# A change to a kernel

A Trainium2 kernel in raw Bass. Each change is traced through the code before it is run; then its result is given, and at the end why.

## The inputs

The reference program's inputs, by name, type and shape:

~~~text
L0_attn_x: float32 [8, 512, 128]
L0_attn_qkv_w: float32 [384, 128]
L0_attn_out_w: float32 [128, 128]
L0_attn_hex_w: float32 [6, 128]
L0_attn_hamming_lambda_logit: float32 []
L0_attn_q6_w: float32 [6, 128]
L0_attn_transforms: float32 [7, 6, 6]
L0_attn_transform_weights: float32 [16, 7]
L0_attn_scale_logit: float32 []
L0_attn_sips_alpha: float32 [1]
L0_attn_sips_beta: float32 [1]
L0_ffn_W_r: float32 [128, 128]
L0_ffn_W_k: float32 [128, 128]
L0_ffn_W_v: float32 [128, 128]
L0_ffn_mu_r: float32 [128]
L0_ffn_mu_k: float32 [128]
~~~

## The kernel

This version passes the check below. Parts that the changes do not touch are left out, as marked.

~~~python
from contextlib import ExitStack
import concourse.bass as bass
from concourse import mybir
from concourse.alu_op_type import AluOpType as ALU
ACT = mybir.ActivationFunctionType
# ... lines 6 to 25 stand in the diff
PAIRS = QUADS * PAIRS_PER_QUAD
LAST_OF_GROUP = [1, 1, 3, 3, 4]
PAIR_BUFFERS = 10
PSUM_PAIRS = 3
# ... lines 30 to 39 stand in the diff
    for t in range(PAIRS):
        uses += PREP_UNITS.get(t, []) if prep else []
        uses += POST_UNITS.get(t, []) if post else []
    return uses
class Side:
    def __init__(self, batches):
        self.last = batches - 1
        self.prologue = ["xT", "q", "k", "F", "G", "v"]
        self.first = period_uses(False, True)
# ... lines 49 to 64 left out
    def through(self, b, use):
        act = use in ACT_UNITS
        uses = self.uses(b)
        return self.start(b, act) + self.of(uses[:uses.index(use) + 1], act)
# ... lines 69 to 75 left out
        last = (self.uses(b - 1) if isinstance(b, int) else self.steady)[-1]
        assert last not in ACT_UNITS
        return False, self.start(b, False)
def build(nc, x, qkv_w, out_w, hex_w, lam_logit, q6_w, transforms, transform_weights, scale_logit,
          alpha, beta, w_r, w_k, w_v, mu_r, mu_k, out):
    B, T, D = x.shape
    H, NT = transform_weights.shape
    NB = hex_w.shape[0]
# ... lines 84 to 94 stand in the diff
        def sb(name, shape, dt=F32):
            return ctx.enter_context(nc.sbuf_tensor(name, shape, dt))
        def sem(name):
            return ctx.enter_context(nc.semaphore(name))
        raw = ctx.enter_context(nc.psum_tensor("raw", [P, PSUM_PAIRS, 1024], F32))
        side_bank = ctx.enter_context(nc.psum_tensor("side_bank", [P, 512], F32))
        sums = ctx.enter_context(nc.psum_tensor("sums", [P, 512], F32))
        ident = sb("ident", [P, P])
# ... lines 103 to 110 left out
        lat_map = sb("lat_map", [P, P])
        scal = sb("scal", [P, 4])
        tanhs = sb("tanhs", [P, 2])
        cols = sb("cols", [P, 8])
        mu = sb("mu", [P, 2])
        mu_prev = sb("mu_prev", [P, 2])
        tr_sb = sb("tr_sb", [NT, NB * NB])
        tw = sb("tw", [H, NT])
        tw_max = sb("tw_max", [H, 1])
        tw_exp = sb("tw_exp", [H, NT])
# ... lines 121 to 147 stand in the diff
        attnT = sb("attnT", [P, T])
        res = sb("res", [P, JB, D])
# ... lines 150 to 155 left out
        x1T = sb("x1T", [P, 1 + T])
        gated = sb("gated", [P, JB, D])
# ... lines 158 to 169 stand in the diff
        s_pool0 = sem("pool_setup")
        s_tanhs, s_twexp = sem("logit_tanhs"), sem("tw_exp_made")
# ... lines 172 to 178 stand in the diff
        scores_done = sem("scores_done")
        exp_done = sem("exp_done")
        mask_done = sem("mask_done")
        pv_done = sem("pv_done")
        sums_read = sem("sums_read")
        dve_unit = sem("dve_unit")
        act_unit = sem("act_unit")
# ... lines 186 to 198 stand in the diff
        bn_done, aggr_done = sem("bn_done"), sem("aggr_done")
        eps_done, rstd_done = sem("eps_done"), sem("rstd_done")
        centred = sem("centred")
        norm_done = sem("norm_done")
# ... lines 203 to 220 left out
        def pair_units(t):
            quad, p = divmod(t, PAIRS_PER_QUAD)
            if p < 2:
# ... lines 224 to 230 stand in the diff
        def pair_probs(t):
            return probs[:, t % PAIR_BUFFERS]
        def lagged(b, t, lag):
            return (b, t - lag) if t >= lag else (b - 1, t - lag + PAIRS)
        def stand_alone(eng):
            eng.sem_inc(passed, 1)
        @block.sync
        def _(sp):
# ... lines 239 to 340 stand in the diff
                if post:
                    store(b - 1)
            def store(n):
                sp.wait_ge(norm_done, 2 * (n + 1))
                stand_alone(sp)
# ... lines 346 to 352 stand in the diff
                period(i + 1, 0, True, True)
            period(B - 1, 1, True, False)
            for half, (_, bs, _) in enumerate(HALVES):
# ... lines 356 to 358 left out
        @block.tensor
# ... lines 360 to 402 stand in the diff
                pe.wait_ge(mask_done, PAIRS * b + last_of_group(t) + 1)
                if t == 0:
                    pe.wait_ge(dve_freed, side_units.through(b - 1, "v"))
                if t == PAIRS // 2 or (t == 0 and not (isinstance(b, int) and b == 0)):
# ... lines 407 to 417 stand in the diff
                              values[par][:, jb, 4 * quad + r, :], rhs, start=(s == 0 and p == 0),
                              stop=(s == 1 and p == PAIRS_PER_QUAD - 1), skip_group_check=True)
# ... lines 420 to 424 left out
            def four_transposes(o, src):
# ... lines 426 to 432 stand in the diff
                if use == "F" and isinstance(b, int) and b < 0:
                    pe.wait_ge(dve_freed, side_units.through(b, "xT"))
                elif before:
                    pe.wait_ge(act_freed if before[0] else dve_freed, before[1])
                done = act_unit if use in ACT_UNITS else dve_unit
# ... lines 438 to 443 left out
                elif use == "F":
                    last = mm(o, w_fT[:], xT[:])
                elif use == "v":
# ... lines 447 to 453 stand in the diff
                    last = four_transposes(o, lambda n: sums_sb[:, k, n * P:(n + 1) * P])
                elif use == "aT":
                    pe.wait_ge(dve_freed, side_units.through(b, "oT1"))
# ... lines 457 to 476 left out
            def values_of(b, par, step):
                for t in range(PAIRS):
                    if VALUES_STEPS[t] == step:
# ... lines 480 to 502 stand in the diff
                return last
# ... lines 504 to 510 stand in the diff
                side(-1, use)
            pe.wait_ge(s_dve0, DVE0_TW)
# ... lines 513 to 525 stand in the diff
            pe.wait_ge(s_zero, 2)
            transposed(raw[:, 2], [wo_perm] + [w_nat[:, n, :] for n in (4, 5, 6)]).then_inc(s_wT, 1)
# ... lines 528 to 578 left out
        def _(act):
            def tanh(b, t):
                act.wait_ge(raw_ready, PAIRS * b + t + 1)
                if not (isinstance(b, int) and b == 0 and t < PAIR_BUFFERS):
                    act.wait_ge(pv_done, PAIRS * b + last_of_group(t) - PAIR_BUFFERS + 1)
                nc.scalar.activation(pair_probs(t), raw[:, t % PSUM_PAIRS, :].rearrange("p (u i) -> p u i", u=2),
                                     ACT.Tanh).then_inc(tanh_done, 1)
# ... lines 586 to 600 stand in the diff
                    ins = nc.scalar.activation(r_tanh[:].rearrange("p n c -> p (n c)"), o, ACT.Tanh, scale=0.5)
                ins.then_inc(act_freed, 1)
# ... lines 603 to 612 stand in the diff
                    act.dma_start(x_nat[:], x[b + 1].rearrange("(n p) c -> p n c", p=P)).then_inc(x_in, 16)
                for t in range(PAIRS):
# ... lines 615 to 621 stand in the diff
            nc.scalar.activation(tw_exp[:], tw[:], ACT.Exp, bias=tw_max[:], scale=1.0 / TEMP,
# ... lines 623 to 630 stand in the diff
                period(i + 1, 0, True, True)
# ... lines 632 to 651 left out
        def _(pool):
# ... lines 653 to 663 left out
            def mask(b, t):
# ... lines 665 to 669 left out
                pool.wait_ge(exp_done, PAIRS * b + t + 1)
                stand_alone(pool)
                for v in blocks:
# ... lines 673 to 686 stand in the diff
                stand_alone(pool)
                nc.gpsimd.tensor_scalar(var_eps[:], mean_var[:, :, 1], LN_EPS, None, ALU.add).then_inc(eps_done, 1)
                pool.wait_ge(eps_done, m + 1)
                nc.gpsimd.tensor_tensor(rstd[:], var_eps[:], minus_half[:], ALU.pow).then_inc(rstd_done, 1)
            def norm(n, which):
# ... lines 692 to 696 left out
                nc.gpsimd.tensor_tensor(dst[:], dst[:], rstd[:].unsqueeze(2).broadcast_to([P, JB, D]),
                                        ALU.mult).then_inc(norm_done, 1)
# ... lines 699 to 718 stand in the diff
                period(i + 1, 0, True, True)
# ... lines 720 to 733 left out
        def _(dve):
            made = [0]
            def link(ins):
                made[0] += 1
                ins.then_inc(s_dve0, 1)
                dve.wait_ge(s_dve0, made[0])
            def mark(value):
                assert made[0] == value, (made[0], value)
# ... lines 742 to 749 left out
            def unit(b, use):
                dve.wait_ge(dve_unit, side_units.through(b, use))
                return side_place(b, use)
            def x_out(n):
                v.tensor_copy(xT[:], unit(n - 1, "xT")).then_inc(dve_freed, 1)
# ... lines 755 to 778 stand in the diff
                    dve.wait_ge(s_pool0, 3 + 4)
                else:
                    dve.wait_ge(pv_done, PAIRS * (n - 1))
                for s in range(2):
                    dst = values[parity[0]][:].rearrange("p j (k s r) m -> p (j k) s r m", k=2, s=2)
                    src = o.rearrange("p (j s r d) -> p j s r d", s=2, r=4, d=HD)
# ... lines 785 to 791 stand in the diff
            def normalise(n, k):
                o = unit(n + 1, f"oT{k}").rearrange("p (n q m) -> p n q m", n=JB, m=NP)
                v.reciprocal(den_inv[:, k], o[:, :, :, HD]).then_inc(den_done, 1)
# ... lines 795 to 817 left out
            def x1_out(n):
                v.tensor_copy(x1T[:, 1:1 + T], unit(n + 1, "x1T")).then_inc(dve_freed, 1)
            def gate(n):
                o = unit(n + 1, "kv").rearrange("p (n c) -> p n c", n=JB)
# ... lines 822 to 830 stand in the diff
            def period(b, par, post, prep):
                parity[0] = 1 - par
                for t in range(PAIRS):
# ... lines 834 to 837 left out
                    if t >= BIAS_LAG or post:
                        main(*lagged(b, t, BIAS_LAG))
                    for stage, *a in PREP.get(t, []) if prep else []:
# ... lines 841 to 870 stand in the diff
            dve.wait_ge(s_small, 16 * 5)
            link(v.tensor_reduce(tw_sum[:], tw[:], AX.X, ALU.max))
# ... lines 873 to 926 stand in the diff
            for k in range(2):
                for s in range(2):
                    src = w_nat[:, 3, :].rearrange("p (k s r d) -> p k s r d", k=2, s=2, r=4)[:, k, s]
# ... lines 930 to 935 left out
            for n, w in enumerate((w_r_mix, w_k_mix)):
                src = raw[:, 2, (n + 1) * P:(n + 2) * P]
# ... lines 938 to 1020 left out
~~~

## The check

Each version is built for the chip and then run in the instruction-level simulator with its race detector on. The run must end, and the outputs must be finite and agree with the reference within bounds. A version can fail by a data race, a semaphore race, a deadlock, NaN or inf, wrong values, a read of memory that it has not written, or a refusal by the build. The simulator fills memory that was never written with NaN and refuses most reads of bytes that still belong to an earlier tile. The race detector takes semaphore waits and drains, with what follows from them, as order. Queue order serves between TensorE's matmuls and transposes, except in the row-tile case below; on another engine it does not order a compute instruction's write after an earlier compute instruction's read, whatever the distance. It also counts as data races, when nothing orders them, two engines on one PSUM bank and 32-partition quadrant, reads included; two matmuls from different row tiles of one tiling mode into one bank and quadrant; and two Pool instructions in which different Q7 cores both read or both write the same 16 partitions, the cores being counted from each operand's start partition. A wait on an engine's compute instruction covers its earlier compute instructions. Most reads of SBUF or PSUM bytes last written under another tensor's name are refused, padding included.

## Change 1, to the kernel above

~~~diff
--- before.py
+++ after.py
@@ -6,20 +6,19 @@
 AX = mybir.AxisListType
 F32 = mybir.dt.float32
 BF16 = mybir.dt.bfloat16
-DVE0_ONES = 1
-DVE0_BETA = 6
-DVE0_WEIGHTS = 10
-DVE0_TWMAX = 12
-DVE0_TW = 17
-DVE0_TWT = 18
-DVE0_LATTICE = 19
-DVE0_ABS = 20
-DVE0_SHIFT = 30
-DVE0_END = 37
+DVE0_BETA = 7
+DVE0_WEIGHTS = 11
+DVE0_TWMAX = 13
+DVE0_TW = 18
+DVE0_TWT = 19
+DVE0_LATTICE = 20
+DVE0_ABS = 22
+DVE0_SHIFT = 27
+DVE0_END = 34
 P = 128
-LEVELS = 3
 LN_EPS = 1e-5
 SAFE_SCORE = 75.0
+ROW_OF_ONES = 30.0
 TEMP = 0.5
 QUADS = 4
 PAIRS_PER_QUAD = 5
@@ -30,10 +29,9 @@
 BIAS_LAG = 1
 EXP_LAG = 3
 VALUES_STEPS = [6, 7, 7, 9, 11, 11, 12, 13, 14, 15, 16, 18, 19, 19, 19, 20, 20, 24, 25, 25]
-Q, K, J, G = range(4)
+Q, K, G = range(3)
 PREP_UNITS = {0: ["xT"], 1: ["F"], 2: ["q"], 3: ["G"], 5: ["k"], 6: ["v"]}
 POST_UNITS = {4: ["oT0"], 7: ["oT1"], 9: ["aT"], 11: ["y"], 14: ["x1T"], 16: ["kk"], 17: ["rr"], 18: ["kv"]}
-AHEAD_FIRST = [2, 3, 4, 7, 9, 18]
 ACT_UNITS = {"F", "kk", "rr"}
 def period_uses(post, prep):
     uses = []
@@ -84,11 +82,12 @@
     HD = D // H
     JB = T // P
     assert D == P and H == 4 * QUADS and JB == 4 and B % 2 == 0
-    QK_ROWS = LEVELS * LEVELS * HD
-    LAT_ROWS = LEVELS * LEVELS * NB
-    SHIFT_ROW = 2 * LAT_ROWS
-    BIAS_ROWS = SHIFT_ROW + LEVELS
-    HEX_J, HEX_I = 32, 96
+    GROUPS = H // 2
+    FEATS = 2 * NB
+    BIAS = FEATS + 1
+    ROW = 32
+    AT_J = 2 * ROW
+    LAT = NB * H
     NP = HD * 2
     side_units = Side(B)
     with ExitStack() as ctx:
@@ -121,27 +120,19 @@
         tw_sum = sb("tw_sum", [H, 1])
         tw_inv = sb("tw_inv", [H, 1])
         twT = sb("twT", [NT, H])
-        lat_abs = sb("lat_abs", [NB, H])
-        shift_col = sb("shift_col", [P, LEVELS, 1], BF16)
-        shift_f = sb("shift_f", [P, 2])
+        lat_abs = sb("lat_abs", [P, H])
         minus_half = sb("minus_half", [P, JB])
-        q_stack = [sb(f"q_stack{n}", [QK_ROWS, H * T], BF16) for n in range(2)]
-        k_stack = [sb(f"k_stack{n}", [QK_ROWS, H * T], BF16) for n in range(2)]
-        i_stack = [sb(f"i_stack{n}", [BIAS_ROWS, H * T], BF16) for n in range(2)]
-        j_stack = [sb(f"j_stack{n}", [BIAS_ROWS, T], BF16) for n in range(2)]
+        i_side = [sb(f"i_side{n}", [P, GROUPS * T]) for n in range(2)]
+        j_side = [sb(f"j_side{n}", [P, GROUPS * T]) for n in range(2)]
         values = [sb(f"values{n}", [P, JB, H, 32]) for n in range(2)]
         probs = sb("probs", [P, PAIR_BUFFERS, 2, T])
         w_nat = probs[:, 9].rearrange("p u (n c) -> p (u n) c", c=P)
         wo_perm = probs[:, 8, 0, 0:P]
         ones = probs[:, 8, 1, :]
-        ones_rows = probs[0:H, 7].rearrange("p u i -> p (u i)").bitcast(BF16)[:, 0:LEVELS * T]
-        shift_row = probs[0:1, 6].rearrange("p u i -> p (u i)").bitcast(BF16)[:, 0:LEVELS * T] \
-            .rearrange("p (l i) -> p l i", l=LEVELS)
+        shift_row = probs[0:1, 6, 0, 0:T]
         x_nat = sb("x_nat", [P, JB, D])
         xT = sb("xT", [P, T])
-        feats = sb("feats", [P, T])
-        whole = sb("whole", [P, 4, T])
-        parts = sb("parts", [P, 4, LEVELS, T], BF16)
+        whole = sb("whole", [P, 3, T])
         x_res = sb("x_res", [P, JB, D])
         sums_sb = sb("sums_sb", [P, 2, T])
         den_inv = sb("den_inv", [P, 2, JB, H // 2])
@@ -158,12 +149,6 @@
         k_act = sb("k_act", [P, T])
         r_tanh = sb("r_tanh", [P, JB, D])
         final = sb("final", [P, JB, D])
-        q_rows = nc.dram_tensor("q_rows", [LEVELS, LEVELS, P, T], BF16, kind="Internal").ap()
-        k_rows = nc.dram_tensor("k_rows", [LEVELS, LEVELS, P, T], BF16, kind="Internal").ap()
-        j_rows = nc.dram_tensor("j_rows", [LEVELS, P, T], BF16, kind="Internal").ap()
-        lattice_i = nc.dram_tensor("lattice_i", [LEVELS, LEVELS, NB * H, T], BF16, kind="Internal").ap()
-        hamming_i = nc.dram_tensor("hamming_i", [LEVELS, LEVELS, NB, T], BF16, kind="Internal").ap()
-        ones_dram = nc.dram_tensor("ones_dram", [H, LEVELS * T], BF16, kind="Internal").ap()
         s_w, s_wf, s_w_late = sem("w_in"), sem("feature_w_in"), sem("late_w_in")
         s_beta, s_small, s_ident, s_zero = sem("beta_in"), sem("small_in"), sem("ident_made"), sem("zeroed")
         s_wT = sem("w_transposed")
@@ -172,7 +157,7 @@
         s_dve0 = sem("dve_setup")
         s_twT, s_lat, s_bound = sem("tw_transposed"), sem("lattice_product"), sem("bound_product")
         s_consts = sem("consts_made")
-        s_ones_d, s_const_rows = sem("ones_in_dram"), sem("const_rows_in")
+        s_const_rows = sem("const_rows_in")
         raw_ready = sem("raw_ready")
         tanh_done = sem("tanh_done")
         bias_ready = sem("bias_ready")
@@ -186,13 +171,8 @@
         dve_freed = sem("dve_freed")
         act_freed = sem("act_freed")
         x_in = sem("x_in")
-        hi_done, mid_done = [sem(f"hi_done{n}") for n in range(4)], [sem(f"mid_done{n}") for n in range(4)]
-        rest_done, lo_done = [sem(f"rest_done{n}") for n in range(4)], [sem(f"lo_done{n}") for n in range(4)]
-        SCR_DMAS = [LEVELS, LEVELS, 1, 2 * LEVELS]
-        scr_in = [sem(f"scratch_in{n}") for n in range(4)]
-        STACK_DMAS = [1, 1, 2, 2]
-        stack_in = [sem(f"stack_in{n}") for n in range(4)]
-        first_qk, first_g, second_in = sem("first_qk_in"), sem("first_g_in"), sem("second_in")
+        LOADS = [2, 2, 4]
+        loaded = [sem(f"{name}_rows_in") for name in ("q", "k", "bias")]
         xres_in = sem("xres_in")
         den_done, attn_done = sem("den_done"), sem("attn_done")
         res_done = sem("res_done")
@@ -224,7 +204,7 @@
                 return [[(4 * quad + r, 0, 0, T)] for r in (2 * p, 2 * p + 1)]
             if p < 4:
                 return [[(4 * quad + r, 1, 0, 3 * P), (4 * quad + r, 3, 3 * P, P)] for r in (2 * p - 4, 2 * p - 3)]
-            return [[(4 * quad + r, 2, (r % 2) * 2 * P, 2 * P) for r in (2 * u, 2 * u + 1)] for u in range(2)]
+            return [[(4 * quad + r, 2, (r // 2) * 2 * P, 2 * P) for r in (u, u + 2)] for u in range(2)]
         def last_of_group(t):
             quad, p = divmod(t, PAIRS_PER_QUAD)
             return quad * PAIRS_PER_QUAD + LAST_OF_GROUP[p]
@@ -239,102 +219,61 @@
             sp.dma_start(x_nat[:], x[0].rearrange("(n p) c -> p n c", p=P)).then_inc(x_in, 16)
             sp.dma_start(w_nat[:, 0:3, :], qkv_w.rearrange("(t p) c -> p t c", p=P)).then_inc(s_w, 16)
             sp.wait_ge(s_zero, 1)
-            for at, w in ((0, q6_w), (HEX_J, hex_w)):
-                sp.dma_start(w_nat[at:at + LEVELS * NB, 7, :],
-                             w.unsqueeze(0).broadcast_to([LEVELS, NB, D])).then_inc(s_wf, 16)
-            sp.dma_start(w_nat[HEX_I:HEX_I + NB, 7, :], hex_w).then_inc(s_wf, 16)
+            for r in range(2):
+                for at, w in ((AT_J + ROW * r, q6_w), (AT_J + ROW * r + NB, hex_w)):
+                    sp.dma_start(w_nat[at:at + NB, 7, :], w).then_inc(s_wf, 16)
             sp.dma_start(scal[:, 3:4], beta.partition_broadcast(P)).then_inc(s_beta, 16)
             for n, s in enumerate((lam_logit, scale_logit, alpha)):
                 sp.dma_start(scal[:, n:n + 1], s.partition_broadcast(P)).then_inc(s_small, 16)
             sp.dma_start(tw[:], transform_weights).then_inc(s_small, 16)
             sp.dma_start(tr_sb[:], transforms.rearrange("t d e -> t (d e)")).then_inc(s_small, 16)
-            sp.wait_ge(s_dve0, DVE0_ONES)
-            sp.dma_start(ones_dram, ones_rows).then_inc(s_ones_d, 16)
-            for n, w in enumerate((out_w, w_r, w_k, w_v)):
-                sp.dma_start(w_nat[:, 3 + n, :], w).then_inc(s_w_late, 16)
-            sp.dma_start(mu[:, 0:1], mu_r.rearrange("(p a) -> p a", a=1)).then_inc(s_w_late, 16)
-            sp.dma_start(mu[:, 1:2], mu_k.rearrange("(p a) -> p a", a=1)).then_inc(s_w_late, 16)
-            sp.wait_ge(s_ones_d, 16)
-            for n in range(2):
-                sp.dma_start(i_stack[n][SHIFT_ROW:BIAS_ROWS, :],
-                             ones_dram.rearrange("h (l i) -> l h i", l=LEVELS)).then_inc(s_const_rows, 16)
-            def to_dram(kind):
-                done = scr_in[kind]
-                if kind == J:
-                    sp.dma_start(j_rows.rearrange("l p i -> p l i"), parts[:, J]).then_inc(done, 16)
-                    return
-                for copy in range(LEVELS):
-                    if kind == Q:
-                        sp.dma_start(q_rows[copy].rearrange("l p i -> p l i"), parts[:, Q]).then_inc(done, 16)
-                    elif kind == K:
-                        sp.dma_start(k_rows[:, copy].rearrange("l p i -> p l i"), parts[:, K]).then_inc(done, 16)
+            def late_weights():
+                for n, w in enumerate((out_w, w_r, w_k, w_v)):
+                    sp.dma_start(w_nat[:, 3 + n, :], w).then_inc(s_w_late, 16)
+                sp.dma_start(mu[:, 0:1], mu_r.rearrange("(p a) -> p a", a=1)).then_inc(s_w_late, 16)
+                sp.dma_start(mu[:, 1:2], mu_k.rearrange("(p a) -> p a", a=1)).then_inc(s_w_late, 16)
+            def load(kind, par):
+                for r in range(2):
+                    if kind == G:
+                        at = AT_J + ROW * r
+                        sp.dma_start(i_side[par][at:at + NB, :].rearrange("e (g i) -> e g i", i=T),
+                                     whole[r * LAT // 2:(r + 1) * LAT // 2, G, :]).then_inc(loaded[G], 16)
+                        sp.dma_start(i_side[par][at + NB:at + FEATS, :].rearrange("e (g i) -> e g i", i=T),
+                                     whole[LAT:LAT + NB, G, :].unsqueeze(1).broadcast_to([NB, GROUPS, T])
+                                     ).then_inc(loaded[G], 16)
                     else:
-                        sp.dma_start(lattice_i[copy].rearrange("l p i -> p l i"),
-                                     parts[0:NB * H, G]).then_inc(done, 16)
-                        sp.dma_start(hamming_i[copy].rearrange("l p i -> p l i"),
-                                     parts[HEX_I:HEX_I + NB, G]).then_inc(done, 16)
-            def load_stack(kind, par, ready, heads=(0, H)):
-                first, n = heads[0] * T, (heads[1] - heads[0]) * T
-                if kind in (Q, K):
-                    src = (q_rows if kind == Q else k_rows).rearrange("a b (d h) i -> (a b d) (h i)", h=H)
-                    sp.dma_start((q_stack if kind == Q else k_stack)[par][:, first:first + n],
-                                 src[:, first:first + n]).then_inc(ready, 16)
-                if kind == J:
-                    for at, row in ((0, 0), (LAT_ROWS, HEX_J)):
-                        sp.dma_start(j_stack[par][at:at + LAT_ROWS, :],
-                                     j_rows[:, row:row + LEVELS * NB, :]).then_inc(ready, 16)
-                if kind == G:
-                    sp.dma_start(i_stack[par][0:LAT_ROWS, first:first + n],
-                                 lattice_i.rearrange("a l (e h) i -> (a l e) (h i)", h=H)[:, first:first + n]
-                                 ).then_inc(ready, 16)
-                    sp.dma_start(i_stack[par][LAT_ROWS:SHIFT_ROW, first:first + n].rearrange("e (h i) -> e h i", i=T),
-                                 hamming_i.rearrange("a l e i -> (a l e) i").unsqueeze(1)
-                                 .broadcast_to([LAT_ROWS, n // T, T])).then_inc(ready, 16)
-            def stacks(n, par):
-                if isinstance(n, int) and n == 1:
-                    sp.wait_ge(first_qk, 16 * (STACK_DMAS[Q] + STACK_DMAS[K]))
-                    sp.wait_ge(first_g, 16 * STACK_DMAS[G])
-                    sp.wait_ge(second_in, 16 * (STACK_DMAS[Q] + STACK_DMAS[K] + STACK_DMAS[G]))
+                        side = (i_side if kind == Q else j_side)[par]
+                        sp.dma_start(side[ROW * r:ROW * r + HD, :].rearrange("d (g i) -> d g i", i=T),
+                                     whole[r * P // 2:(r + 1) * P // 2, kind, :]).then_inc(loaded[kind], 16)
+            def operands(n, par):
                 if not (isinstance(n, int) and n < 2):
                     sp.wait_ge(raw_ready, PAIRS * (n - 1))
                     stand_alone(sp)
                     sp.wait_ge(bias_ready, PAIRS * (n - 1))
                     stand_alone(sp)
-                for kind in (J, G, Q, K):
-                    sp.wait_ge(lo_done[kind], n + 1)
+                for kind, use in ((Q, "q"), (G, "G"), (K, "k")):
+                    sp.wait_ge(dve_freed, side_units.through(n - 1, use))
                     stand_alone(sp)
-                    sp.wait_ge(stack_in[kind], 16 * STACK_DMAS[kind] * n)
-                    to_dram(kind)
-                    sp.wait_ge(scr_in[kind], 16 * SCR_DMAS[kind] * (n + 1))
-                    load_stack(kind, par, stack_in[kind])
-            def first_stacks():
-                for kind in (Q, K):
-                    sp.wait_ge(lo_done[kind], 1)
-                    to_dram(kind)
-                for kind in (Q, K):
-                    sp.wait_ge(scr_in[kind], 16 * SCR_DMAS[kind])
-                    load_stack(kind, 0, first_qk, (0, 4))
-                for kind in (J, G):
-                    sp.wait_ge(lo_done[kind], 1)
-                    to_dram(kind)
-                sp.wait_ge(scr_in[J], 16 * SCR_DMAS[J])
-                load_stack(J, 0, stack_in[J])
-                sp.wait_ge(scr_in[G], 16 * SCR_DMAS[G])
-                load_stack(G, 0, first_g, (0, 4))
+                    load(kind, par)
+            def first_operands():
+                for kind, use in ((Q, "q"), (K, "k"), (G, "G")):
+                    sp.wait_ge(dve_freed, side_units.through(-1, use))
+                    load(kind, 0)
+                    if kind == K:
+                        late_weights()
                 sp.wait_ge(s_consts, 1)
                 for n in range(2):
-                    sp.dma_start(j_stack[n][SHIFT_ROW:BIAS_ROWS, :], shift_row).then_inc(s_const_rows, 16)
-                for kind in (Q, K, G):
-                    load_stack(kind, 0, second_in, (4, 8))
-                for kind in (Q, K, G):
-                    load_stack(kind, 0, stack_in[kind], (8, H))
+                    for r in range(2):
+                        at = AT_J + ROW * r + FEATS
+                        sp.dma_start(i_side[n][at:at + 1, :].rearrange("e (g i) -> e g i", i=T),
+                                     shift_row.unsqueeze(1).broadcast_to([1, GROUPS, T])).then_inc(s_const_rows, 16)
             def period(b, par, post, prep):
                 if post:
                     sp.wait_ge(dve_freed, side_units.start(b, False))
                     stand_alone(sp)
                     sp.dma_start(x_res[:], x[b - 1].rearrange("(n p) c -> p n c", p=P)).then_inc(xres_in, 16)
                 if prep:
-                    stacks(b + 1, 1 - par)
+                    operands(b + 1, 1 - par)
                 if post and not prep:
                     sp.wait_ge(dve_freed, side_units.through(b, "y"))
                     sp.dma_start(x_res[:], x[b].rearrange("(n p) c -> p n c", p=P)).then_inc(xres_in, 16)
@@ -346,7 +285,7 @@
                 sp.dma_start(out[n].rearrange("(n p) c -> p n c", p=P), final[:]).then_inc(stored, 16)
                 sp.wait_ge(stored, 16 * (n + 1))
                 stand_alone(sp)
-            first_stacks()
+            first_operands()
             period(0, 0, False, True)
             with sp.Fori(1, B - 2, 2) as i:
                 period(i, 1, True, True)
@@ -360,43 +299,63 @@
         def _(pe):
             def mm(o, lhsT, rhs, start=True, stop=True, **kw):
                 return nc.tensor.matmul(o, lhsT, rhs, start=start, stop=stop, **kw)
-            def scores(b, par, t):
+            def scores_wait(b, t):
                 first = isinstance(b, int) and b == 0
-                if first and t == 0:
-                    pe.wait_ge(first_qk, 16 * (STACK_DMAS[Q] + STACK_DMAS[K]))
-                elif first and t == PAIRS_PER_QUAD:
-                    pe.wait_ge(second_in, 16 * (STACK_DMAS[Q] + STACK_DMAS[K] + STACK_DMAS[G]))
-                elif t == (2 * PAIRS_PER_QUAD if first else 0):
-                    pe.wait_ge(stack_in[Q], 16 * STACK_DMAS[Q] * (b + 1))
-                    pe.wait_ge(stack_in[K], 16 * STACK_DMAS[K] * (b + 1))
+                if t == 0:
+                    pe.wait_ge(loaded[Q], 16 * LOADS[Q] * (b + 1))
+                    pe.wait_ge(loaded[K], 16 * LOADS[K] * (b + 1))
                 if first and t < PSUM_PAIRS:
                     pe.wait_ge(s_dve0, DVE0_END if t else DVE0_WEIGHTS)
                 else:
                     before = t - PSUM_PAIRS if t >= PSUM_PAIRS else \
                         max(o for o in range(PAIRS) if o % PSUM_PAIRS == t) - PAIRS
                     pe.wait_ge(scores_done, PAIRS * b + before + 1)
-                for u, bank in enumerate(pair_units(t)):
-                    for h, jb, at, n in bank:
-                        last = mm(raw[:, t % PSUM_PAIRS, 512 * u + at:512 * u + at + n],
-                                  k_stack[par][:, h * T + jb * P:h * T + (jb + 1) * P],
-                                  q_stack[par][:, h * T + jb * P:(h + 1) * T])
+            def biases_wait(b, t):
+                if t == 0:
+                    pe.wait_ge(loaded[G], 16 * LOADS[G] * (b + 1))
+                    pe.wait_ge(act_freed, side_units.through(b - 1, "F"))
+                if isinstance(b, int) and b == 0 and t == 0:
+                    pe.wait_ge(s_const_rows, 16 * 4)
+                pe.wait_ge(tanh_done, PAIRS * b + t + 1)
+            def score(par, t, u, n):
+                h, jb, at, width = pair_units(t)[u][n]
+                r, g = ROW * (h % 2), h // 2
+                return mm(raw[:, t % PSUM_PAIRS, 512 * u + at:512 * u + at + width],
+                          j_side[par][r:r + HD, g * T + jb * P:g * T + (jb + 1) * P],
+                          i_side[par][r:r + HD, g * T + jb * P:(g + 1) * T])
+            def bias(par, t, u, n):
+                h, jb, at, width = pair_units(t)[u][n]
+                r, g = AT_J + ROW * (h % 2), h // 2
+                return mm(raw[:, t % PSUM_PAIRS, 512 * u + at:512 * u + at + width],
+                          j_side[par][r:r + BIAS, jb * P:(jb + 1) * P],
+                          i_side[par][r:r + BIAS, g * T + jb * P:(g + 1) * T])
+            def pieces(t):
+                return len(pair_units(t)[0])
+            def scores(b, par, t):
+                scores_wait(b, t)
+                for n in range(pieces(t)):
+                    for u in range(2):
+                        last = score(par, t, u, n)
                 last.then_inc(raw_ready, 1)
             def biases(b, par, t):
-                first = isinstance(b, int) and b == 0
-                if t == 0:
-                    pe.wait_ge(stack_in[J], 16 * STACK_DMAS[J] * (b + 1))
-                if first and t == 0:
-                    pe.wait_ge(first_g, 16 * STACK_DMAS[G])
-                    pe.wait_ge(s_const_rows, 16 * 4)
-                elif t == (2 * PAIRS_PER_QUAD if first else 0):
-                    pe.wait_ge(stack_in[G], 16 * STACK_DMAS[G] * (b + 1))
-                pe.wait_ge(tanh_done, PAIRS * b + t + 1)
-                for u, bank in enumerate(pair_units(t)):
-                    for h, jb, at, n in bank:
-                        last = mm(raw[:, t % PSUM_PAIRS, 512 * u + at:512 * u + at + n],
-                                  j_stack[par][:, jb * P:(jb + 1) * P],
-                                  i_stack[par][:, h * T + jb * P:(h + 1) * T])
+                biases_wait(b, t)
+                for n in range(pieces(t)):
+                    for u in range(2):
+                        last = bias(par, t, u, n)
                 last.then_inc(bias_ready, 1)
+            def both(b, par, t, next_b, next_par, next_t):
+                biases_wait(b, t)
+                scores_wait(next_b, next_t)
+                for n in range(max(pieces(t), pieces(next_t))):
+                    for u in range(2):
+                        if n < pieces(t):
+                            last_bias = bias(par, t, u, n)
+                            if (n, u) == (pieces(t) - 1, 1):
+                                last_bias.then_inc(bias_ready, 1)
+                        if n < pieces(next_t):
+                            last = score(next_par, next_t, u, n)
+                            if (n, u) == (pieces(next_t) - 1, 1):
+                                last.then_inc(raw_ready, 1)
             def weighted(b, par, t):
                 quad, p = divmod(t, PAIRS_PER_QUAD)
                 k, s = divmod(quad, 2)
@@ -407,11 +366,11 @@
                     pe.wait_ge(sums_read, 2 * b + k)
                 first_pair = last_of_group(t) - (1 if p < 4 else 0)
                 def head(r, a, z):
-                    return pair_probs(first_pair + (r // 2 if p < 4 else 0))[:, r % 2 if p < 4 else r // 2, a:z]
+                    return pair_probs(first_pair + (r // 2 if p < 4 else 0))[:, r % 2, a:z]
                 jb, first, cols_of = [
                     (0, 0, lambda r: head(r, 0, T // 2)), (0, T // 2, lambda r: head(r, T // 2, T)),
                     (1, P, lambda r: head(r, 0, 3 * P)), (3, 3 * P, lambda r: head(r, 3 * P, T)),
-                    (2, 2 * P, lambda r: head(r, (r % 2) * 2 * P, (r % 2 + 1) * 2 * P))][p]
+                    (2, 2 * P, lambda r: head(r, (r // 2) * 2 * P, (r // 2 + 1) * 2 * P))][p]
                 for r in range(4):
                     rhs = cols_of(r)
                     last = mm(sums[32 * r:32 * r + 32, first:first + rhs.shape[-1]],
@@ -426,7 +385,7 @@
                 for n in range(JB):
                     last = nc.tensor.transpose(o[:, n * P:(n + 1) * P], src(n), ident[:])
                 return last
-            def side(b, use):
+            def side(b, use, par=1):
                 nx, pv = b + 1, b - 1
                 o = side_place(b, use)
                 before = side_units.before(b, use)
@@ -447,7 +406,7 @@
                     last = four(o, xT, wvT[:])
                 elif use == "G":
                     pe.wait_ge(act_freed, side_units.through(b, "F"))
-                    last = mm(o, lat_map[:], feats[:])
+                    last = mm(o, lat_map[AT_J:AT_J + FEATS, :], j_side[1 - par][AT_J:AT_J + FEATS, 0:T])
                 elif use in ("oT0", "oT1"):
                     k = int(use[-1])
                     pe.wait_ge(sums_read, 2 * pv + 1 + k)
@@ -480,23 +439,20 @@
                         weighted(b, par, t)
             def period(b, par, post, prep):
                 for t in range(PAIRS):
-                    def ahead():
-                        if t + 1 < PAIRS:
-                            scores(b, par, t + 1)
-                        elif prep:
-                            scores(b + 1, 1 - par, 0)
-                    if t >= BIAS_LAG or post:
-                        batch, pair = lagged(b, t, BIAS_LAG)
-                        biases(batch, par if t >= BIAS_LAG else 1 - par, pair)
-                    if t in AHEAD_FIRST:
-                        ahead()
+                    ahead = (b, par, t + 1) if t + 1 < PAIRS else (b + 1, 1 - par, 0) if prep else None
+                    behind = (b, par, t - BIAS_LAG) if t >= BIAS_LAG else \
+                        (b - 1, 1 - par, t - BIAS_LAG + PAIRS) if post else None
+                    if ahead and behind:
+                        both(*behind, *ahead)
+                    elif ahead:
+                        scores(*ahead)
+                    else:
+                        biases(*behind)
                     for use in (PREP_UNITS.get(t, []) if prep else []) + (POST_UNITS.get(t, []) if post else []):
-                        side(b, use)
+                        side(b, use, par)
                     if post:
                         values_of(b - 1, 1 - par, t + PAIRS)
                     values_of(b, par, t)
-                    if t not in AHEAD_FIRST:
-                        ahead()
             def transposed(out, names):
                 for n, src in enumerate(names):
                     last = nc.tensor.transpose(out[:, n * P:(n + 1) * P], src, ident[:])
@@ -504,7 +460,7 @@
             pe.wait_ge(s_ident, 1)
             side(-1, "xT")
             pe.wait_ge(s_w, 16)
-            pe.wait_ge(s_wf, 16 * 3)
+            pe.wait_ge(s_wf, 16 * 4)
             transposed(raw[:, 0], [w_nat[:, n, :] for n in (0, 1, 7, 2)]).then_inc(s_wT, 1)
             pe.wait_ge(s_dve0, DVE0_WEIGHTS)
             for use in ("q", "k", "F"):
@@ -513,13 +469,13 @@
             nc.tensor.transpose(raw[0:NT, 1, 0:H], tw[:], ident[0:H, 0:H]).then_inc(s_twT, 1)
             pe.wait_ge(s_dve0, DVE0_TWT)
             for e in range(NB):
-                last = mm(raw[0:NB, 1, 512 + e * H:512 + (e + 1) * H],
+                last = mm(raw[AT_J:AT_J + NB, 1, 512 + e * H:512 + (e + 1) * H],
                           tr_sb[:].rearrange("t (d e) -> t d e", e=NB)[:, :, e], twT[:])
             last.then_inc(s_lat, 1)
             pe.wait_ge(s_dve0, DVE0_LATTICE)
             side(-1, "G")
             pe.wait_ge(s_dve0, DVE0_ABS)
-            mm(raw[:, 1, 0:H], ones[0:NB, 0:P], lat_abs[:]).then_inc(s_bound, 1)
+            mm(raw[:, 1, 0:H], ones[AT_J:AT_J + NB, 0:P], lat_abs[AT_J:AT_J + NB, :]).then_inc(s_bound, 1)
             side(-1, "v")
             scores(0, 0, 0)
             pe.wait_ge(s_w_late, 16 * 6)
@@ -586,15 +542,15 @@
             def exp(b, t):
                 act.wait_ge(scores_done, PAIRS * b + t + 1)
                 nc.scalar.activation(pair_probs(t), pair_probs(t), ACT.Exp).then_inc(exp_done, 1)
-            def side(b, use):
-                nx, pv = b + 1, b - 1
-                early = isinstance(b, int) and b < 0
+            def side(b, use, par=1):
+                nx = b + 1
                 o = side_place(b, use)
                 act.wait_ge(act_unit, side_units.through(b, use))
                 if use == "F":
-                    if not early:
-                        act.wait_ge(lo_done[J], nx)
-                    ins = nc.scalar.activation(feats[:], o, ACT.Tanh)
+                    if not (isinstance(nx, int) and nx < 2):
+                        act.wait_ge(bias_ready, PAIRS * (nx - 1))
+                    ins = nc.scalar.activation(j_side[1 - par][AT_J:P, 0:T], o[AT_J:P], ACT.Tanh,
+                                               bias=cols[AT_J:P, 7:8])
                 elif use == "kk":
                     ins = nc.scalar.activation(k_act[:], o, ACT.Relu)
                 elif use == "rr":
@@ -603,10 +559,10 @@
                 if use == "kk":
                     act.wait_ge(act_freed, side_units.through(b, "kk"))
                     nc.scalar.activation(k_act[:], k_act[:], ACT.Square).then_inc(kact_done, 1)
-            def sides(b, t, post, prep):
+            def sides(b, par, t, post, prep):
                 for use in (PREP_UNITS.get(t, []) if prep else []) + (POST_UNITS.get(t, []) if post else []):
                     if use in ACT_UNITS:
-                        side(b, use)
+                        side(b, use, par)
             def period(b, par, post, prep):
                 if prep:
                     act.wait_ge(dve_unit, side_units.start(b, False))
@@ -615,7 +571,7 @@
                     tanh(b, t)
                     if t >= EXP_LAG or post:
                         exp(*lagged(b, t, EXP_LAG))
-                    sides(b, t, post, prep)
+                    sides(b, par, t, post, prep)
             act.wait_ge(s_small, 16 * 5)
             nc.scalar.activation(tanhs[:], scal[:, 0:2], ACT.Tanh, scale=0.5).then_inc(s_tanhs, 1)
             act.wait_ge(s_dve0, DVE0_TWMAX)
@@ -623,8 +579,7 @@
                                  accum_out=tw_sum[:]).then_inc(s_twexp, 1)
             side(-1, "F")
             act.wait_ge(s_dve0, DVE0_SHIFT)
-            nc.scalar.activation(shift_row, shift_col[0:1].broadcast_to([1, LEVELS, T]),
-                                 ACT.Copy).then_inc(s_consts, 1)
+            nc.scalar.activation(shift_row, cols[0:1, 6:7].broadcast_to([1, T]), ACT.Copy).then_inc(s_consts, 1)
             period(0, 0, False, True)
             with act.Fori(1, B - 2, 2) as i:
                 period(i, 1, True, True)
@@ -673,14 +628,6 @@
                     last = nc.gpsimd.affine_select(out=v, in_=v, compare_op=ALU.is_ge, fill=0.0, base=0,
                                                    pattern=[[0, v.shape[1]], [1, P]], channel_multiplier=-1)
                 last.then_inc(mask_done, 1)
-            def rest(n, kind):
-                pool.wait_ge(hi_done[kind], n + 1)
-                nc.gpsimd.tensor_tensor(whole[:, kind, :], feats[:] if kind == J else whole[:, kind, :],
-                                        parts[:, kind, 0, :], ALU.subtract).then_inc(rest_done[kind], 1)
-            def lo(n, kind):
-                pool.wait_ge(mid_done[kind], n + 1)
-                nc.gpsimd.tensor_tensor(parts[:, kind, 2, :], whole[:, kind, :], parts[:, kind, 1, :],
-                                        ALU.subtract).then_inc(lo_done[kind], 1)
             def inv_std(n, which):
                 m = 2 * n + which
                 pool.wait_ge(aggr_done, JB * (m + 1))
@@ -699,20 +646,13 @@
             def gated_residual(n):
                 pool.wait_ge(dve_freed, side_units.through(n + 1, "kv"))
                 nc.gpsimd.tensor_tensor(res[:], gated[:], x1[:], ALU.add).then_inc(gate_done, 1)
-            PREP = {2: [(rest, J)], 3: [(rest, G)], 4: [(rest, Q), (lo, J)], 5: [(lo, G)], 6: [(rest, K), (lo, Q)],
-                    8: [(lo, K)]}
             POST = {11: [(inv_std, 0)], 12: [(norm, 0)], 18: [(gated_residual,)], 19: [(inv_std, 1), (norm, 1)]}
             def period(b, par, post, prep):
                 for t in range(PAIRS):
                     if t >= EXP_LAG or post:
                         mask(*lagged(b, t, EXP_LAG))
-                    for stage, *a in PREP.get(t, []) if prep else []:
-                        stage(b + 1, *a)
                     for stage, *a in POST.get(t, []) if post and (prep or t < PAIRS - 1) else []:
                         stage(b - 1, *a)
-            for kind in (K, J):
-                rest(0, kind)
-                lo(0, kind)
             period(0, 0, False, True)
             with pool.Fori(1, B - 2, 2) as i:
                 period(i, 1, True, True)
@@ -755,24 +695,11 @@
             def projected(n, kind):
                 o = unit(n - 1, "qk"[kind])
                 if not (isinstance(n, int) and n == 0):
-                    dve.wait_ge(lo_done[kind], n)
+                    dve.wait_ge(loaded[kind], 16 * LOADS[kind] * n)
                 if kind == Q:
                     v.tensor_scalar(whole[:, Q, :], o, cols[:, 2:3], None, ALU.mult).then_inc(dve_freed, 1)
                 else:
                     v.tensor_copy(whole[:, K, :], o).then_inc(dve_freed, 1)
-            def hi(n, kind):
-                if kind in (Q, K):
-                    dve.wait_ge(dve_freed, side_units.through(n - 1, "qk"[kind]))
-                elif kind == G:
-                    dve.wait_ge(dve_freed, side_units.through(n - 1, "G"))
-                else:
-                    dve.wait_ge(act_freed, side_units.through(n - 1, "F"))
-                if not (isinstance(n, int) and n == 0):
-                    dve.wait_ge(scr_in[kind], 16 * SCR_DMAS[kind] * n)
-                v.tensor_copy(parts[:, kind, 0, :], feats[:] if kind == J else whole[:, kind, :]).then_inc(hi_done[kind], 1)
-            def mid(n, kind):
-                dve.wait_ge(rest_done[kind], n + 1)
-                v.tensor_copy(parts[:, kind, 1, :], whole[:, kind, :]).then_inc(mid_done[kind], 1)
             def values_in(n):
                 o = unit(n - 1, "v")
                 if isinstance(n, int) and n < 2:
@@ -785,7 +712,10 @@
                     last = v.tensor_copy(dst[:, :, s, :, NP * s:NP * s + HD], src[:, :, s])
                 last.then_inc(dve_freed, 1)
             def features_i(n):
-                v.tensor_copy(whole[:, G, :], unit(n - 1, "G")).then_inc(dve_freed, 1)
+                o = unit(n - 1, "G")
+                if not (isinstance(n, int) and n == 0):
+                    dve.wait_ge(loaded[G], 16 * LOADS[G] * n)
+                v.tensor_copy(whole[:, G, :], o).then_inc(dve_freed, 1)
             def sums_out(n, k):
                 dve.wait_ge(pv_done, PAIRS * n + (k + 1) * PAIRS // 2)
                 v.tensor_copy(sums_sb[:, k, :], sums[:]).then_inc(sums_read, 1)
@@ -822,9 +752,7 @@
                 dve.wait_ge(act_freed, side_units.through(n + 1, "rr"))
                 v.scalar_tensor_tensor(out=gated[:], in0=r_tanh[:], scalar=1.0, in1=o, op0=ALU.add,
                                        op1=ALU.mult).then_inc(dve_freed, 1)
-            PREP = {0: [(x_out,)], 2: [(projected, Q), (hi, J)], 3: [(features_i,), (hi, G)],
-                    4: [(hi, Q), (mid, J)], 5: [(projected, K), (mid, G)], 6: [(values_in,), (hi, K), (mid, Q)],
-                    8: [(mid, K)]}
+            PREP = {0: [(x_out,)], 2: [(projected, Q)], 3: [(features_i,)], 5: [(projected, K)], 6: [(values_in,)]}
             POST = {4: [(normalise, 0)], 7: [(normalise, 1)], 9: [(attn_out,)],
                     11: [(residual,), (stats, 0, 0), (stats, 0, 1), (moments, 0)], 14: [(x1_out,)],
                     18: [(gate,)], 19: [(stats, 1, 0), (stats, 1, 1), (moments, 1)]}
@@ -841,30 +769,24 @@
                         stage(b + 1, *a)
                     for stage, *a in POST.get(t, []) if post else []:
                         stage(b - 1, *a)
-            def rest_here(kind):
-                dve.wait_ge(hi_done[kind], 1)
-                w = whole[:, kind, :]
-                v.tensor_tensor(w, w, parts[:, kind, 0, :], ALU.subtract).then_inc(rest_done[kind], 1)
-            def lo_here(kind):
-                dve.wait_ge(mid_done[kind], 1)
-                v.tensor_tensor(parts[:, kind, 2, :], whole[:, kind, :], parts[:, kind, 1, :],
-                                ALU.subtract).then_inc(lo_done[kind], 1)
             parity = [0]
             v.memset(w_nat[:, 7, :], 0.0).then_inc(s_zero, 1)
-            link(v.memset(ones_rows, 1.0))
-            mark(DVE0_ONES)
             link(v.memset(minus_half[:], -0.5))
             link(v.memset(x1T[:, 0:1], 0.0))
             link(v.memset(lat_map[:], 0.0))
             link(v.memset(ones, 1.0))
+            dve.wait_ge(s_ident, 1)
+            link(v.tensor_tensor(cols[:, 7:8], ident[:, AT_J + FEATS:AT_J + BIAS],
+                                 ident[:, AT_J + ROW + FEATS:AT_J + ROW + BIAS], ALU.add))
+            link(v.tensor_scalar(cols[:, 7:8], cols[:, 7:8], ROW_OF_ONES, None, ALU.mult))
             x_out(0)
             dve.wait_ge(s_beta, 16)
             link(v.reciprocal(cols[:, 2:3], scal[:, 3:4]))
             mark(DVE0_BETA)
             dve.wait_ge(s_wT, 1)
             for n, w in enumerate((wqT, wkT)):
-                link(v.tensor_copy(w[:].rearrange("p (d h) -> p d h", h=H),
-                                   raw[:, 0, n * P:(n + 1) * P].rearrange("p (h d) -> p d h", h=H)))
+                link(v.tensor_copy(w[:].rearrange("p (r d g) -> p r d g", r=2, d=HD),
+                                   raw[:, 0, n * P:(n + 1) * P].rearrange("p (g r d) -> p r d g", r=2, d=HD)))
             link(v.tensor_copy(w_fT[:], raw[:, 0, 2 * P:3 * P]))
             link(v.tensor_copy(wvT[:], raw[:, 0, 3 * P:4 * P]))
             mark(DVE0_WEIGHTS)
@@ -873,54 +795,40 @@
             link(v.tensor_scalar(tw_max[:], tw_sum[:], -1.0 / TEMP, None, ALU.mult))
             mark(DVE0_TWMAX)
             projected(0, Q)
-            hi(0, Q)
-            rest_here(Q)
-            mid(0, Q)
             projected(0, K)
-            hi(0, K)
-            lo_here(Q)
             dve.wait_ge(s_tanhs, 1)
             link(v.tensor_scalar(cols[:, 0:1], tanhs[:, 0:1], 0.25, 0.25, ALU.mult, ALU.add))
             link(v.tensor_scalar(cols[:, 1:2], tanhs[:, 1:2], 1.0 / NB, 1.0 / NB, ALU.mult, ALU.add))
             dve.wait_ge(s_ident, 1)
-            link(v.tensor_scalar(lat_map[HEX_I:P, HEX_I:P], ident[HEX_I:P, HEX_I:P], cols[HEX_I:P, 0:1], None,
-                                 ALU.mult))
+            link(v.tensor_scalar(lat_map[AT_J:AT_J + ROW, LAT:LAT + NB], ident[AT_J:AT_J + ROW, AT_J + NB:AT_J + FEATS],
+                                 cols[AT_J:AT_J + ROW, 0:1], None, ALU.mult))
             dve.wait_ge(s_twexp, 1)
             link(v.reciprocal(tw_inv[:], tw_sum[:]))
             link(v.tensor_scalar(tw[:], tw_exp[:], tw_inv[:], None, ALU.mult))
             mark(DVE0_TW)
-            mid(0, K)
             dve.wait_ge(s_twT, 1)
             link(v.tensor_copy(twT[:], raw[0:NT, 1, 0:H]))
             mark(DVE0_TWT)
-            hi(0, J)
             dve.wait_ge(s_lat, 1)
-            link(v.tensor_scalar(lat_map[0:NB, 0:NB * H], raw[0:NB, 1, 512:512 + NB * H], cols[0:NB, 1:2], None,
-                                 ALU.mult))
+            link(v.tensor_scalar(lat_map[AT_J:AT_J + NB, 0:LAT].rearrange("d (r e g) -> d r e g", r=2, e=NB),
+                                 raw[AT_J:AT_J + NB, 1, 512:512 + LAT].rearrange("d (e g r) -> d r e g", r=2, e=NB),
+                                 cols[AT_J:AT_J + NB, 1:2], None, ALU.mult))
             mark(DVE0_LATTICE)
-            link(v.tensor_reduce(lat_abs[:], lat_map[0:NB, 0:NB * H].rearrange("d (e h) -> d h e", h=H), AX.X,
-                                 ALU.add, apply_absolute_value=True))
+            for r in range(2):
+                link(v.tensor_reduce(lat_abs[AT_J:AT_J + NB, r * GROUPS:(r + 1) * GROUPS],
+                                     lat_map[AT_J:AT_J + NB, r * LAT // 2:(r + 1) * LAT // 2].rearrange(
+                                         "d (e g) -> d g e", e=NB), AX.X, ALU.add, apply_absolute_value=True))
             mark(DVE0_ABS)
             link(v.scalar_tensor_tensor(out=cols[:, 3:4], in0=scal[:, 2:3], scalar=-1.0, in1=scal[:, 2:3],
                                         op0=ALU.mult, op1=ALU.max))
             link(v.scalar_tensor_tensor(out=cols[:, 4:5], in0=cols[:, 0:1], scalar=float(NB), in1=cols[:, 3:4],
                                         op0=ALU.mult, op1=ALU.add))
             features_i(0)
-            hi(0, G)
-            mid(0, J)
-            rest_here(G)
-            mid(0, G)
-            lo_here(G)
             dve.wait_ge(s_bound, 1)
             link(v.tensor_reduce(cols[:, 5:6], raw[:, 1, 0:H], AX.X, ALU.max))
             link(v.scalar_tensor_tensor(out=cols[:, 6:7], in0=cols[:, 4:5], scalar=-1.0, in1=cols[:, 5:6],
                                         op0=ALU.mult, op1=ALU.subtract))
             link(v.tensor_scalar(cols[:, 6:7], cols[:, 6:7], SAFE_SCORE, 0.0, ALU.add, ALU.min))
-            link(v.tensor_copy(shift_col[:, 0], cols[:, 6:7]))
-            link(v.tensor_tensor(shift_f[:, 0:1], cols[:, 6:7], shift_col[:, 0], ALU.subtract))
-            link(v.tensor_copy(shift_col[:, 1], shift_f[:, 0:1]))
-            link(v.tensor_tensor(shift_f[:, 1:2], shift_f[:, 0:1], shift_col[:, 1], ALU.subtract))
-            link(v.tensor_copy(shift_col[:, 2], shift_f[:, 1:2]))
             mark(DVE0_SHIFT)
             values_in(0)
             dve.wait_ge(s_w_late, 16 * 6)
~~~

### Trace

1. The diff in order.
- Constants: the `DVE0_*` marks are renumbered, `LEVELS` goes, and `ROW_OF_ONES` is new.
- `AHEAD_FIRST` and kind `J` go.
- Shapes: `GROUPS`, `FEATS`, `BIAS`, `ROW=32`, `AT_J=64` and `LAT` arrive. The bf16 stacks become fp32 `i_side`/`j_side` with two buffers each, `feats` and `parts` go, and `whole` shrinks to 3.
- The DRAM scratch tensors go. Semaphores `hi/mid/rest/lo_done`, `scr_in` and `stack_in` give way to `loaded[3]`.
- `pair_units`: the p = 4 case pairs heads (u, u+2).
- SP: weight rows go to partitions 64 and 96, loads go SBUF to SBUF, and the shift row goes to `i_side`.
- PE: new `scores_wait`, `biases_wait` and interleaving `both`, a new period body, and `G` with 12 rows from partition 64.
- ACT: `F` writes `j_side`. Pool and DVE lose the splitting stages, and DVE setup uses partition 64.

2. Marks. The links are minus_half, x1T, lat_map, ones and two on `cols[:, 7:8]`, six in all. The reciprocal makes 7, equal to `DVE0_BETA`. Four weights give 11 and tw_max gives 13. Columns 0 and 1, lat_map, tw_inv and tw give 18; then 19, 20, two reduces to 22, and five more to 27. `DVE0_END` is 7 above that, as it was before. No assert fires.

3. Do row tiles meet in one bank? Heads sit at partition 32*(h%2), biases at 64+32*(h%2). For p < 2, bank 0 has r = 2p (even) and bank 1 has 2p+1 (odd). For p = 2 and 3 a bank holds one head. For p = 4, bank u holds r = u and u+2, one parity. So the pieces of one pair in a bank share a row tile. A bias comes after `pe.wait_ge(tanh_done, ...)`, hence after its score has finished. Closed by the new `pair_units`.

4. Who writes the operand rows? HD = 8, and with NB = 6 (an old layout of NB*H = 96 rows before HEX_I = 96 fits that), FEATS = 12 and BIAS = 13. `j_side` rows 64 to 127 come from ACT; row 76 is tanh(0+30) = 1 through `cols[:, 7:8]`, which is 30 at partitions 76 and 108. `i_side` rows 64 to 75 and 96 to 107 come from `load(G)`, four DMAs, equal to LOADS[G]. Rows 76 and 108 come from the shift DMAs, 4 x 16, which PE waits for. The q and k rows are two DMAs each. Every row read is written.

5. Reuse of `whole`. `projected` waits for `loaded[kind] >= 16*2*n` and `features_i` for 64n, so the earlier loads have finished reading. SP rewrites the sides only after `raw_ready` and `bias_ready` reach 20(n-1). `F` for batch nx waits for `bias_ready >= 20(nx-1)`, after the last use of that parity. These close.

6. Space: the four new sides take 64 KiB per partition, where the six large stacks took 96 KiB. There is less in use than before.

7. PE `both` puts two waits ahead of all its matmuls:
`biases_wait(b, t)`
`scores_wait(next_b, next_t)`
The old body issued `biases(...)` completely before `ahead()`, whatever `AHEAD_FIRST` said. Can the score wait need the bias that stands behind it?

8. Middle trip, t = 10 in period 0: behind is pair 9, ahead is pair 11. `before = 11 - 3 = 8`, so the wait is `scores_done >= 9`. That is pair 8, whose bias was issued in the trip t = 9. Slots are 9%3 = 0 and 11%3 = 2. This goes through.

9. First trips, b = 0: t = 0 has no behind, so `scores(0,0,1)` waits for DVE0_END only. At t = 1, behind is pair 0 and ahead is pair 2, again DVE0_END. At t = 2, ahead is 3 and before is 0: `scores_done >= 1`, with bias 0 issued at t = 1. Fine.

10. Last trip of period 0, t = 19 with prep true: `ahead = (1, 1, 0)` and `behind = (0, 0, 18)`. The call is `both(0, 0, 18, 1, 1, 0)`. Now `scores_wait(1, 0)` has next_t = 0 below PSUM_PAIRS, and `first` is false. `before = max(o with o % 3 == 0) - 20 = 18 - 20 = -2`. The wait is `scores_done >= 20*1 - 2 + 1 = 19`, meaning pairs 0 to 18 are all done. The slots agree: pair 18 and the next batch's pair 0 both use slot 0.

11. Has the bias of pair 18 been issued by then? The trip t = 18 issued bias 17 and score 19. Bias 18 is the first matmul after the wait in this same `both`. So PE stands at `scores_done >= 19` with `bias_ready` at 18.

12. Can `scores_done` reach 19 without bias 18? The body of DVE's `main` is left out. Its printed call is lagged by BIAS_LAG, it feeds `exp`, which waits for `scores_done`, and the slot is handed back by that count. It is the stage that adds the bias from `raw` to the tanh, so it must follow `bias_ready`. Pair 18 is then not added before its bias runs, and DVE stops at 18. PE waits for DVE, and DVE for an instruction behind PE's wait. No other engine issues matmuls.

13. A second place repeats it: t = 0 of a period with post has behind (b-1, 19) and ahead (b, 1). `before = 19 - 20 = -1`, so the wait is 20b, which needs pair 19's own bias. It lies later and is not reached.

14. Is anything earlier reported first? The bound product reads `ones[64:70]` and `lat_abs[64:70]`, both linked before `DVE0_ABS`. The lattice output goes to partitions 64 to 69, and DVE reads it on the same partitions after `s_lat`. `G` reads `j_side` after `act_freed` and `lat_map` after `DVE0_LATTICE`. Loads from `whole` follow `dve_freed`. Each of these has its wait, and no operand found is illegal.

15. Forecast: the build and the first 19 trips should go through. The batch boundary at t = 19 then blocks PE on every schedule, since the cycle is in program order. The remaining doubt is the unprinted `main`. A hang is expected.

Verdict before the run: it deadlocks (chance of passing: 4 in 100).

### Result

The version deadlocked.

~~~text
DeadlockException: Deadlock detected!
simulate(): machine quiescent with 40 timeline(s) still parked — deadlock:
  Core 0: PE waits for DVE, DVE waits for PE.
  The program has branches, so an instruction said to be still to come may never run.
  Core 0: PE is stuck at I-519 (Matmult, kernel.py:301): scores_done (Sem120) is 18 and must be >= 19. DVE I-3122 (TensorScalarPtr, kernel.py:687) wo
~~~

## Trying a fix

Steps 10 to 12 found it: PE's stuck Matmult at line 301 is held by `scores_done` at 18, needing 19, with bias 18 still behind it. The DVE half is cut. Step 13's batch-start trip has the same slip; both trips need the whole bias before the score's wait.

~~~diff
--- before.py
+++ after.py
@@ -443,10 +443,11 @@
                     behind = (b, par, t - BIAS_LAG) if t >= BIAS_LAG else \
                         (b - 1, 1 - par, t - BIAS_LAG + PAIRS) if post else None
-                    if ahead and behind:
+                    if ahead and behind and 0 < t < PAIRS - 1:
                         both(*behind, *ahead)
-                    elif ahead:
-                        scores(*ahead)
                     else:
-                        biases(*behind)
+                        if behind:
+                            biases(*behind)
+                        if ahead:
+                            scores(*ahead)
                     for use in (PREP_UNITS.get(t, []) if prep else []) + (POST_UNITS.get(t, []) if post else []):
                         side(b, use, par)
~~~

At t = 19 and t = 0 the bias now signals `bias_ready` before the slot's wait, so counts 19 and 20b become reachable. Trips 1 to 18 keep `both`; there the awaited pair lies before the pair behind. Counts and space stay the same. The remaining risk is a fault in later batches that the hang hid: a reuse race on the two-buffer sides, a left-out DVE stage placed before `main`, or wrong values. Chance of passing: 80 in 100.

The patched version passed the check.

The pass confirms that the cyclic wait is gone at both batch-boundary trips, and that the rest of the change meets the check; the patched version was not run on a chip. This is a cure: PE's order really changes. It gives up interleaving at t = 0 and t = 19, while trips 1 to 18 keep `both`. The test on `t` is fitted to `BIAS_LAG = 1`, `PSUM_PAIRS = 3` and 20 pairs; with other values the trips to leave out must be worked out again. The run does not test the two excluded trips separately.

## Why change 1 failed

The deciding rule comes from the code and the message: a wait may not need an instruction queued behind it on the same engine. The replaced body kept to it in every trip, because `biases(...)` ran in full before `ahead()`. A chip would hang too: the Trainium skill's page on debugging hangs names unsatisfiable semaphore waits as a usual cause.

The trace in hindsight. The forecast of the trace was right, and steps 10 and 11 decided it. Step 12 rested on the left-out body of `main`; the message supports its reading by naming PE and DVE as waiting for each other. Step 4 took NB = 6 as a guess from the old layout. Step 13's second place was not reached by the failing run. The patched version closes it together with the first, and its pass shows no fault behind them in what steps 3 to 6 and 14 went through.

To carry over. When two groups of instructions are interleaved and their waits hoisted to the front, compute each hoisted wait for every kind of trip, those that wrap into the next batch included, and check that nothing it needs stands behind it, above all where the pair count is no multiple of the slot count.
